# Macaron block: token-shift feed-forward, gated linear attention, second feed-forward, with residuals

A Trainium2 kernel in raw Bass, and a series of changes to it. Each change is traced through the code, then its result is given.

The kernel walks the tokens in `NB` blocks of 512 and keeps all of `xs` in SBUF, with one hand-written program per engine. In the first phase each block gets a layer norm, a token-shifted feed-forward added at half weight, and a second norm followed by the k, v, u and q products; the k-v sums go to `kv_part` and q is saved by DMA to `q_store`. After the per-batch sums, the second phase multiplies the saved q by `kv_bd`, normalizes each head with Newton steps, gates, projects, adds to `xs` and runs the feed-forward again before the store. Products with the weights are formed from high and low float32r parts in three matmuls, and several buffers share bytes, such as `q_out` with `xn["A"]` and `q_blk` with part of `w_hi`. All ordering between engines and DMAs comes from counted semaphores, most of which grow by a fixed amount per block.

## The inputs

The reference program's inputs, by name, type and shape:

~~~text
L0_attn_x: float32 [2, 2048, 256]
L0_attn_Wq: float32 [256, 256]
L0_attn_Wk: float32 [256, 256]
L0_attn_Wv: float32 [256, 256]
L0_attn_Wu: float32 [256, 256]
L0_attn_Wo: float32 [256, 256]
L0_ffn_W_r: float32 [256, 256]
L0_ffn_W_k: float32 [256, 256]
L0_ffn_W_v: float32 [256, 256]
L0_ffn_mu_r: float32 [256]
L0_ffn_mu_k: float32 [256]
~~~

## The kernel

This version passes the check below.

~~~python
from contextlib import ExitStack
import concourse.bass as bass
from concourse import mybir
F32 = mybir.dt.float32
F32R = mybir.dt.float32r
I32 = mybir.dt.int32
ALU = mybir.AluOpType
ACT = mybir.ActivationFunctionType
AX_X = mybir.AxisListType.X
P = 128
D = 256
HALVES = D // P
HEAD = 16
TILES = 4
BLOCK = TILES * P
ROW = TILES * D
BANK = 512
LN_EPS = 1e-5
NORM_EPS = 1e-12
RSQRT_MAGIC = 0x5F3759DF
NEWTON_STEPS = 3
WEIGHTS = ("ffn_k", "ffn_r", "ffn_v", "k", "v", "u", "q", "o")
COL = {name: D * n for n, name in enumerate(WEIGHTS)}
def macaron(nc, x, w_t, mu_r, mu_k, out):
    tokens = x.shape[0]
    batches, seq = 2, tokens // 2
    NB = tokens // BLOCK
    BB = seq // BLOCK
    assert x.shape[1] == D and seq % BLOCK == 0 and NB == batches * BB
    with ExitStack() as ctx:
        def sb(name, shape, dt=F32):
            return ctx.enter_context(nc.sbuf_tensor(name, shape, dt))
        def sem(name):
            return ctx.enter_context(nc.semaphore(name))
        xs = sb("xs", [P, NB * ROW])
        silu_u = sb("silu_u", [P, NB * ROW])
        q_store = sb("q_store", [P, NB * HALVES * BLOCK])
        kv_part = sb("kv_part", [P, NB * D])
        w_raw = silu_u[:, 0:len(WEIGHTS) * HALVES * D].rearrange(
            "p (n c e) -> p n c e", n=len(WEIGHTS), c=HALVES)
        w_hi = sb("w_hi", [P, HALVES, len(WEIGHTS) * D], F32R)
        w_lo = sb("w_lo", [P, HALVES, len(WEIGHTS) * D], F32R)
        mu = sb("mu", [P, 2, HALVES])
        one_mu = sb("one_mu", [P, 2, HALVES])
        ident = sb("ident", [P, P])
        head_mask = sb("head_mask", [P, P])
        keep = sb("keep", [P, 2 * NB])
        minus_half = sb("minus_half", [P, TILES])
        zeros = sb("zeros", [P, TILES])
        wait_here = sb("wait_here", [P, 1])
        stats = {k: sb("stats" + k, [P, TILES, 6]) for k in "AB"}
        meanvar = {k: sb("meanvar" + k, [P, TILES, 2]) for k in "AB"}
        var_eps = {k: sb("var_eps" + k, [P, TILES]) for k in "AB"}
        neg_mean = {k: sb("neg_mean" + k, [P, TILES]) for k in "AB"}
        rstd = {k: sb("rstd" + k, [P, TILES]) for k in "AB"}
        shift = {k: sb("shift" + k, [P, TILES]) for k in "AB"}
        kv_bd = sb("kv_bd", [P, NB * D])
        xn = {"A": sb("xnA", [P, TILES, D]),
              "B": kv_bd[:, 0:ROW].rearrange("p (t d) -> p t d", t=TILES)}
        xt = sb("xt", [P, HALVES, 1 + BLOCK])
        mix = sb("mix", [P, 2, HALVES, BLOCK])
        mix_hi = sb("mix_hi", [P, 2, HALVES, BLOCK], F32R)
        mix_lo = sb("mix_lo", [P, 2, HALVES, BLOCK], F32R)
        act_k = sb("act_k", [P, HALVES, BLOCK])
        act_hi = sb("act_hi", [P, HALVES, BLOCK], F32R)
        act_lo = sb("act_lo", [P, HALVES, BLOCK], F32R)
        gate = sb("gate", [P, 2, BANK])
        x2_hi = sb("x2_hi", [P, HALVES, BLOCK], F32R)
        x2_lo = sb("x2_lo", [P, HALVES, BLOCK], F32R)
        k_tok = kv_bd[:, ROW:2 * ROW].rearrange("p (t d) -> p t d", t=TILES)
        v_tok = sb("v_tok", [P, TILES, D])
        kv_sum = v_tok
        q_out = xn["A"][:].rearrange("p t d -> p (t d)")
        q_blk = w_hi[:, 0, COL["k"]:COL["k"] + HALVES * BLOCK].bitcast(F32)
        squares = kv_part[:, 0:ROW].rearrange("p (n e) -> p n e", n=2)
        heads = ROW // HEAD
        head_ss = sb("head_ss", [P, heads])
        head_half = sb("head_half", [P, heads], I32)
        head_rn = sb("head_rn", [P, heads])
        head_y = sb("head_y", [P, heads])
        head_t = sb("head_t", [P, heads])
        scale_u = v_tok[:].rearrange("p t d -> p (t d)")
        gout = kv_part[:, ROW:2 * ROW].rearrange("p (t d) -> p t d", t=TILES)
        g_hi, g_lo = x2_hi, x2_lo
        ps01 = ctx.enter_context(nc.psum_tensor("ps01", [P, 2, BANK], F32))
        ps23 = ctx.enter_context(nc.psum_tensor("ps23", [P, 2, BANK], F32))
        ps45 = ctx.enter_context(nc.psum_tensor("ps45", [P, 2, BANK], F32))
        ps67 = ctx.enter_context(nc.psum_tensor("ps67", [P, 2, BANK], F32))
        s_x_in = sem("s_x_in")
        s_w_in = [sem(f"s_w_in_{n}") for n in WEIGHTS]
        s_mu_in = sem("s_mu_in")
        s_const = sem("s_const")
        s_keep = sem("s_keep")
        s_w_hi = sem("s_w_hi")
        s_w_lo = sem("s_w_lo")
        s_bn = {k: sem("s_bn" + k) for k in "AB"}
        s_mv = {k: sem("s_mv" + k) for k in "AB"}
        s_pool = {k: sem("s_pool" + k) for k in "AB"}
        s_ln = {k: sem("s_ln" + k) for k in "AB"}
        s_xn = {k: sem("s_xn" + k) for k in "AB"}
        s_t = {k: sem("s_t" + k) for k in "AB"}
        s_halo = sem("s_halo")
        s_xt = sem("s_xt")
        s_prev = sem("s_prev")
        s_mix = sem("s_mix")
        s_mix_hi = sem("s_mix_hi")
        s_klo = sem("s_klo")
        s_rlo = sem("s_rlo")
        s_k = sem("s_k")
        s_r = sem("s_r")
        s_relu_k = sem("s_relu_k")
        s_act_k = sem("s_act_k")
        s_act_hi = sem("s_act_hi")
        s_act_lo = sem("s_act_lo")
        s_gate = sem("s_gate")
        s_f = sem("s_f")
        s_gated = sem("s_gated")
        s_x1 = sem("s_x1")
        s_x2_hi = sem("s_x2_hi")
        s_x2_lo = sem("s_x2_lo")
        s_kv = sem("s_kv")
        s_kv_tok = sem("s_kv_tok")
        s_u = sem("s_u")
        s_sig_u = sem("s_sig_u")
        s_silu = sem("s_silu")
        s_q = sem("s_q")
        s_q_blk = sem("s_q_blk")
        s_q_saved = sem("s_q_saved")
        s_kvs = sem("s_kvs")
        s_kv_part = sem("s_kv_part")
        s_sum = sem("s_sum")
        s_kv_bd = sem("s_kv_bd")
        s_q_back = sem("s_q_back")
        s_o = sem("s_o")
        s_sq = sem("s_sq")
        s_ss = sem("s_ss")
        s_newton = sem("s_newton")
        s_rn = sem("s_rn")
        s_scale_u = sem("s_scale_u")
        s_gout = sem("s_gout")
        s_gt = sem("s_gt")
        s_g_hi = sem("s_g_hi")
        s_g_lo = sem("s_g_lo")
        s_wo = sem("s_wo")
        s_x2 = sem("s_x2")
        s_x3 = sem("s_x3")
        s_out = sem("s_out")
        NEWTON_OPS = 3 + 3 * NEWTON_STEPS - 1
        def row(tile, block, start=0, n=ROW):
            return tile[:, bass.ds(block * ROW + start, n)]
        block = ctx.enter_context(nc.Block())
        @block.sync
        def _(sp):
            def load_x(b):
                sp.dma_start(row(xs, b).rearrange("p (t d) -> p t d", t=TILES),
                             x[bass.ds(b * BLOCK, BLOCK), :].rearrange("(t p) d -> p t d", p=P)
                             ).then_inc(s_x_in, 16)
                sp.wait_ge(s_x_in, (b + 1) * 16)
            def save_q(a):
                sp.wait_ge(s_q_blk, (a + 1) * HALVES)
                sp.dma_start(row(q_store, a), q_out).then_inc(s_q_saved, 16)
            def load_q(j):
                if j == 0:
                    sp.wait_ge(s_q_saved, 16 * NB)
                else:
                    sp.wait_ge(s_o, j * 2)
                sp.dma_start(q_blk, row(q_store, j)).then_inc(s_q_back, 16)
            def store_x(b):
                sp.wait_ge(s_x3, (b + 1) * 2)
                sp.dma_start(out[bass.ds(b * BLOCK, BLOCK), :].rearrange("(t p) d -> p t d", p=P),
                             row(xs, b).rearrange("p (t d) -> p t d", t=TILES)).then_inc(s_out, 16)
            for b in range(NB):
                load_x(b)
            for a in range(NB):
                save_q(a)
            load_q(0)
            load_q(1)
            for j in range(2, NB):
                load_q(j)
                store_x(j - 2)
            store_x(NB - 2)
            store_x(NB - 1)
            sp.wait_ge(s_out, 16 * NB)
        @block.gpsimd
        def _(pool):
            nc.gpsimd.memset(ident[:], 0.0).then_inc(s_const, 1)
            nc.gpsimd.memset(head_mask[:], 1.0 / HEAD).then_inc(s_const, 1)
            nc.gpsimd.memset(minus_half[:], -0.5).then_inc(s_const, 1)
            nc.gpsimd.memset(zeros[:], 0.0).then_inc(s_const, 1)
            pool.wait_ge(s_const, 4)
            nc.gpsimd.affine_select(out=ident[:], in_=ident[:], compare_op=ALU.not_equal, fill=1.0, base=0,
                                    pattern=[[-1, P]], channel_multiplier=1).then_inc(s_const, 1)
            by_head = head_mask[:].rearrange("p (h e) -> p h e", e=HEAD)
            nc.gpsimd.affine_select(out=by_head, in_=by_head, compare_op=ALU.is_ge, fill=0.0, base=0,
                                    pattern=[[-HEAD, P // HEAD], [0, HEAD]],
                                    channel_multiplier=1).then_inc(s_const, 1)
            pool.wait_ge(s_const, 6)
            nc.gpsimd.affine_select(out=by_head, in_=by_head, compare_op=ALU.is_ge, fill=0.0, base=HEAD - 1,
                                    pattern=[[HEAD, P // HEAD], [0, HEAD]],
                                    channel_multiplier=-1).then_inc(s_const, 1)
            def ln_scales(kind, n, first=False):
                pool.wait_ge(s_mv[kind], (n + 1) * TILES)
                nc.gpsimd.tensor_tensor(neg_mean[kind][:], zeros[:], meanvar[kind][:, :, 0],
                                        ALU.subtract).then_inc(s_pool[kind], 1)
                nc.gpsimd.tensor_scalar(var_eps[kind][:], meanvar[kind][:, :, 1], 1.0, LN_EPS,
                                        ALU.mult, ALU.add).then_inc(s_pool[kind], 1)
                pool.wait_ge(s_pool[kind], (n + 1) * 2)
                if not first:
                    pool.wait_ge(s_xn[kind], n * TILES)
                nc.gpsimd.tensor_tensor(rstd[kind][:], var_eps[kind][:], minus_half[:],
                                        ALU.pow).then_inc(s_ln[kind], 1)
                pool.wait_ge(s_ln[kind], n * 2 + 1)
                nc.gpsimd.tensor_tensor(shift[kind][:], neg_mean[kind][:], rstd[kind][:],
                                        ALU.mult).then_inc(s_ln[kind], 1)
            def mix_low(rk, f, s_low, s_used, first=False):
                for h in range(HALVES):
                    pool.wait_ge(s_mix_hi, f * 4 + rk * 2 + h + 1)
                    if not first and h == 0:
                        pool.wait_ge(s_used, f * 2)
                    nc.gpsimd.tensor_tensor(mix_lo[:, rk, h, :], mix[:, rk, h, :],
                                            mix_hi[:, rk, h, :].bitcast(F32),
                                            ALU.subtract).then_inc(s_low, 1)
            def scale_gate(j, first=False):
                pool.wait_ge(s_rn, j + 1)
                if not first:
                    pool.wait_ge(s_gout, j * 2)
                nc.gpsimd.tensor_tensor(scale_u[:].rearrange("p (n e) -> p n e", e=HEAD),
                                        row(silu_u, j).rearrange("p (n e) -> p n e", e=HEAD),
                                        head_rn[:].unsqueeze(2).to_broadcast([P, heads, HEAD]),
                                        ALU.mult).then_inc(s_scale_u, 1)
            def add_ffn2(f):
                b = f - NB
                for n in range(2):
                    pool.wait_ge(s_gated, f * 2 + n + 1)
                    xb = row(xs, b, n * BANK, BANK)
                    nc.gpsimd.tensor_tensor(xb, xb, gate[:, n, :], ALU.add).then_inc(s_x3, 1)
            ln_scales("A", 0, first=True)
            mix_low(1, 0, s_rlo, s_r, first=True)
            ln_scales("A", 1)
            mix_low(1, 1, s_rlo, s_r)
            ln_scales("B", 0, first=True)
            with pool.Fori(1, NB - 1) as i:
                ln_scales("A", i + 1)
                mix_low(1, i + 1, s_rlo, s_r)
                ln_scales("B", i)
            ln_scales("B", NB - 1)
            scale_gate(0, first=True)
            scale_gate(1)
            ln_scales("A", NB)
            mix_low(0, NB, s_klo, s_k)
            mix_low(1, NB, s_rlo, s_r)
            with pool.Fori(2, NB) as j:
                scale_gate(j)
                ln_scales("A", j + (NB - 1))
                mix_low(0, j + (NB - 1), s_klo, s_k)
                mix_low(1, j + (NB - 1), s_rlo, s_r)
                add_ffn2(j + (NB - 2))
            ln_scales("A", 2 * NB - 1)
            mix_low(0, 2 * NB - 1, s_klo, s_k)
            mix_low(1, 2 * NB - 1, s_rlo, s_r)
            add_ffn2(2 * NB - 2)
            add_ffn2(2 * NB - 1)
        @block.scalar
        def _(act):
            for n, name in enumerate(WEIGHTS):
                act.dma_start(w_raw[:, n, :, :], w_t[name].rearrange("(c p) e -> p c e", p=P)
                              ).then_inc(s_w_in[n], 16)
                if n == 0:
                    act.dma_start(mu[:, 0, :], mu_k).then_inc(s_mu_in, 16)
                    act.dma_start(mu[:, 1, :], mu_r).then_inc(s_mu_in, 16)
            def split_weights(lo, hi):
                for n in range(lo, hi):
                    act.wait_ge(s_w_in[n], 16)
                    cols = slice(n * D, (n + 1) * D)
                    nc.scalar.activation(w_hi[:, :, cols], w_raw[:, n, :, :], ACT.Identity,
                                         scale=0.5 if WEIGHTS[n] == "ffn_v" else 1.0).then_inc(s_w_hi, 1)
            def normalize(kind, n, b, first=False, q_saved=0):
                act.wait_ge(s_ln[kind], (n + 1) * 2)
                if not first:
                    act.wait_ge(s_t[kind], n * HALVES)
                if isinstance(q_saved, int) and q_saved == 0:
                    pass
                else:
                    act.wait_ge(s_q_saved, q_saved * 16)
                for t in range(TILES):
                    nc.scalar.activation(xn[kind][:, t, :], row(xs, b, t * D, D), ACT.Identity,
                                         bias=shift[kind][:, t:t + 1],
                                         scale=rstd[kind][:, t:t + 1]).then_inc(s_xn[kind], 1)
            def mix_previous(f, first=False):
                if first:
                    act.wait_ge(s_keep, 3)
                    act.wait_ge(s_keep, 3)
                else:
                    act.wait_ge(s_mix, f * 4)
                    nc.scalar.activation(xt[:, :, 0:1], xt[:, :, BLOCK:BLOCK + 1], ACT.Copy,
                                         scale=keep[:, bass.ds(f, 1)]).then_inc(s_halo, 1)
                    act.wait_ge(s_halo, f * 1)
                for h in range(HALVES):
                    act.wait_ge(s_t["A"], f * 2 + h + 1)
                    nc.scalar.activation(xt[:, h, 1:1 + BLOCK], ps23[:, h, :], ACT.Identity).then_inc(s_xt, 1)
                if not first:
                    act.wait_ge(s_klo, f * 2)
                    act.wait_ge(s_rlo, f * 2)
                for rk in range(2):
                    for h in range(HALVES):
                        act.wait_ge(s_xt, f * 2 + h + 1)
                        nc.scalar.activation(mix[:, rk, h, :], xt[:, h, 0:BLOCK], ACT.Copy,
                                             scale=one_mu[:, rk, h:h + 1]).then_inc(s_prev, 1)
            def mix_high(f, first=False):
                for rk in range(2):
                    if not first:
                        act.wait_ge((s_k, s_r)[rk], f * 2)
                    for h in range(HALVES):
                        act.wait_ge(s_mix, f * 4 + rk * 2 + h + 1)
                        nc.scalar.activation(mix_hi[:, rk, h, :], mix[:, rk, h, :],
                                             ACT.Identity).then_inc(s_mix_hi, 1)
            def square_relu(f, s_added=None, added=0, first=False):
                if not first:
                    act.wait_ge(s_act_lo, f * 2)
                for h in range(HALVES):
                    act.wait_ge(s_k, f * 2 + h + 1)
                    nc.scalar.activation(act_k[:, h, :], ps23[:, h, :], ACT.Relu).then_inc(s_relu_k, 1)
                if not first:
                    act.wait_ge(s_f, f * 2)
                for h in range(HALVES):
                    act.wait_ge(s_relu_k, f * 2 + h + 1)
                    nc.scalar.activation(act_hi[:, h, :], act_k[:, h, :], ACT.Square).then_inc(s_act_hi, 1)
                    nc.scalar.activation(act_k[:, h, :], act_k[:, h, :], ACT.Square).then_inc(s_act_k, 1)
                for n in range(2):
                    act.wait_ge(s_r, f * 2 + n + 1)
                    if s_added is not None and n == 0:
                        act.wait_ge(s_added, added)
                    nc.scalar.activation(gate[:, n, :], ps45[:, n, :], ACT.Sigmoid).then_inc(s_gate, 1)
            def high_of(ps, hi, a, s_from, s_to, s_used, used):
                for h in range(HALVES):
                    act.wait_ge(s_from, a * 2 + h + 1)
                    if used is not None and h == 0:
                        act.wait_ge(s_used, used)
                    nc.scalar.activation(hi[:, h, :], ps[:, h, :], ACT.Identity).then_inc(s_to, 1)
            def keep_kv(a, first=False):
                for t in range(TILES):
                    act.wait_ge(s_kv, a * TILES + t + 1)
                    if not first and t == 0:
                        act.wait_ge(s_kvs, a * 1)
                    nc.scalar.activation(k_tok[:, t, :], ps67[:, t % 2, 0:D], ACT.Relu).then_inc(s_kv_tok, 1)
                    nc.scalar.activation(v_tok[:, t, :], ps67[:, t % 2, D:2 * D],
                                         ACT.Identity).then_inc(s_kv_tok, 1)
            def sigmoid_u(a, first=False):
                for n in range(2):
                    act.wait_ge(s_u, a * 2 + n + 1)
                    if first and n == 0:
                        act.wait_ge(s_w_lo, len(WEIGHTS))
                    nc.scalar.activation(row(silu_u, a, n * BANK, BANK), ps01[:, n, :], ACT.Sigmoid).then_inc(s_sig_u, 1)
            def relu_q(a, ln_used, first=False):
                for h in range(HALVES):
                    act.wait_ge(s_q, a * 2 + h + 1)
                    if h == 0:
                        act.wait_ge(s_t["A"], ln_used * 2)
                        if not first:
                            act.wait_ge(s_q_saved, a * 16)
                    nc.scalar.activation(q_out[:, h * BLOCK:(h + 1) * BLOCK], ps67[:, h, :],
                                         ACT.Relu).then_inc(s_q_blk, 1)
            def square_heads(j, first=False):
                for n in range(2):
                    act.wait_ge(s_o, j * 2 + n + 1)
                    if not first and n == 0:
                        act.wait_ge(s_ss, j * 2)
                    nc.scalar.activation(squares[:, n, :], ps67[:, n, :], ACT.Square,
                                         scale=float(HEAD) ** -0.5).then_inc(s_sq, 1)
            def x2_high(a, first=False):
                high_of(ps01, x2_hi, a, s_t["B"], s_x2_hi, s_q, None if first else a * 2)
            def g_high(j, first=False):
                high_of(ps67, g_hi, j, s_gt, s_g_hi, s_wo, None if first else j * 2)
            split_weights(0, 2)
            normalize("A", 0, 0, first=True)
            mix_previous(0, first=True)
            mix_high(0, first=True)
            split_weights(2, len(WEIGHTS))
            normalize("A", 1, 1)
            square_relu(0, first=True)
            mix_previous(1)
            mix_high(1)
            normalize("B", 0, 0, first=True)
            def phase1(i, first=False, last=False):
                square_relu(i, s_x1, i * 2)
                x2_high(i - 1, first=first)
                if not last:
                    normalize("A", i + 1, i + 1, q_saved=0 if first else i - 1)
                keep_kv(i - 1, first=first)
                if not last:
                    mix_previous(i + 1)
                    mix_high(i + 1)
                sigmoid_u(i - 1, first=first)
                relu_q(i - 1, i + (1 if last else 2), first=first)
                normalize("B", i, i)
            phase1(1, first=True)
            with act.Fori(2, NB - 1) as i:
                phase1(i)
            phase1(NB - 1, last=True)
            x2_high(NB - 1)
            keep_kv(NB - 1)
            sigmoid_u(NB - 1)
            relu_q(NB - 1, NB)
            square_heads(0, first=True)
            g_high(0, first=True)
            square_heads(1)
            normalize("A", NB, 0, q_saved=NB)
            g_high(1)
            mix_previous(NB)
            mix_high(NB)
            def phase2(j, s_added, added):
                square_heads(j)
                normalize("A", j + (NB - 1), j - 1)
                square_relu(j + (NB - 2), s_added, added)
                g_high(j)
                mix_previous(j + (NB - 1))
                mix_high(j + (NB - 1))
            phase2(2, s_x1, 2 * NB)
            with act.Fori(3, NB) as j:
                phase2(j, s_x3, (j - 2) * 2)
            normalize("A", 2 * NB - 1, NB - 1)
            square_relu(2 * NB - 2, s_x3, 2 * (NB - 2))
            mix_previous(2 * NB - 1)
            mix_high(2 * NB - 1)
            square_relu(2 * NB - 1, s_x3, 2 * (NB - 1))
        @block.vector
        def _(dve):
            nc.vector.memset(keep[:], 1.0).then_inc(s_keep, 1)
            nc.vector.memset(xt[:, :, 0:1], 0.0).then_inc(s_keep, 1)
            dve.wait_ge(s_keep, 2)
            nc.vector.memset(keep[:, 0:2 * NB:BB], 0.0).then_inc(s_keep, 1)
            dve.wait_ge(s_mu_in, 32)
            nc.vector.tensor_scalar(one_mu[:], mu[:], -1.0, 1.0, ALU.mult, ALU.add).then_inc(s_keep, 1)
            def split_weights(lo, hi):
                for n in range(lo, hi):
                    dve.wait_ge(s_w_hi, n + 1)
                    cols = slice(n * D, (n + 1) * D)
                    nc.vector.scalar_tensor_tensor(
                        out=w_lo[:, :, cols], in0=w_raw[:, n, :, :],
                        scalar=0.5 if WEIGHTS[n] == "ffn_v" else 1.0,
                        in1=w_hi[:, :, cols].bitcast(F32), op0=ALU.mult, op1=ALU.subtract).then_inc(s_w_lo, 1)
            def ln_stats(kind, n, b, first=False):
                nc.vector.memset(wait_here[:], 0.0)
                for t in range(TILES):
                    nc.vector.bn_stats(stats[kind][:, t, :], row(xs, b, t * D, D)).then_inc(s_bn[kind], 1)
                if not first:
                    dve.wait_ge(s_ln[kind], n * 2)
                dve.wait_ge(s_bn[kind], (n + 1) * TILES)
                nc.vector.memset(wait_here[:], 0.0)
                for t in range(TILES):
                    nc.vector.bn_aggr(meanvar[kind][:, t, :], stats[kind][:, t, :]).then_inc(s_mv[kind], 1)
            def mix_current(rk, f):
                for h in range(HALVES):
                    dve.wait_ge(s_prev, f * 4 + rk * 2 + h + 1)
                    m = mix[:, rk, h, :]
                    nc.vector.scalar_tensor_tensor(out=m, in0=xt[:, h, 1:1 + BLOCK], scalar=mu[:, rk, h:h + 1],
                                                   in1=m, op0=ALU.mult, op1=ALU.add).then_inc(s_mix, 1)
            def k_mix_low(f, first=False):
                for h in range(HALVES):
                    dve.wait_ge(s_mix_hi, f * 4 + h + 1)
                    if not first and h == 0:
                        dve.wait_ge(s_k, f * 2)
                    nc.vector.tensor_tensor(mix_lo[:, 0, h, :], mix[:, 0, h, :],
                                            mix_hi[:, 0, h, :].bitcast(F32), ALU.subtract).then_inc(s_klo, 1)
            def act_low(f, first=False):
                for h in range(HALVES):
                    dve.wait_ge(s_act_k, f * 2 + h + 1)
                    dve.wait_ge(s_act_hi, f * 2 + h + 1)
                    if not first and h == 0:
                        dve.wait_ge(s_f, f * 2)
                    nc.vector.tensor_tensor(act_lo[:, h, :], act_k[:, h, :],
                                            act_hi[:, h, :].bitcast(F32), ALU.subtract).then_inc(s_act_lo, 1)
            def gate_ffn(f):
                for n in range(2):
                    dve.wait_ge(s_f, f * 2 + n + 1)
                    dve.wait_ge(s_gate, f * 2 + n + 1)
                    nc.vector.tensor_tensor(gate[:, n, :], ps45[:, n, :], gate[:, n, :],
                                            ALU.mult).then_inc(s_gated, 1)
            def add_ffn1(f):
                for n in range(2):
                    dve.wait_ge(s_gated, f * 2 + n + 1)
                    xb = row(xs, f, n * BANK, BANK)
                    nc.vector.tensor_tensor(xb, xb, gate[:, n, :], ALU.add).then_inc(s_x1, 1)
            def low_of(ps, hi, lo, a, s_from, s_to):
                for h in range(HALVES):
                    dve.wait_ge(s_from, a * 2 + h + 1)
                    nc.vector.tensor_tensor(lo[:, h, :], ps[:, h, :], hi[:, h, :].bitcast(F32),
                                            ALU.subtract).then_inc(s_to, 1)
            def silu(a):
                for n in range(2):
                    dve.wait_ge(s_sig_u, a * 2 + n + 1)
                    su = row(silu_u, a, n * BANK, BANK)
                    nc.vector.tensor_tensor(su, ps01[:, n, :], su, ALU.mult).then_inc(s_silu, 1)
            def keep_kv_part(a):
                dve.wait_ge(s_kvs, a + 1)
                nc.vector.tensor_copy(kv_part[:, bass.ds(a * D, D)], ps01[:, 0, 0:D]).then_inc(s_kv_part, 1)
            def sum_kv(batch):
                first = batch * BB
                dve.wait_ge(s_kv_part, first + BB)
                for n in range(1, BB):
                    a = kv_part[:, first * D:(first + 1) * D] if n == 1 else kv_sum[:, batch, :]
                    if n > 1:
                        dve.wait_ge(s_sum, batch * (BB - 1) + n - 1)
                    nc.vector.tensor_tensor(kv_sum[:, batch, :], a, kv_part[:, (first + n) * D:(first + n + 1) * D],
                                            ALU.add).then_inc(s_sum, 1)
                dve.wait_ge(s_sum, (batch + 1) * (BB - 1))
                dve.wait_ge(s_const, 7)
                for n in range(BB):
                    nc.vector.tensor_tensor(
                        kv_bd[:, (first + n) * D:(first + n + 1) * D].rearrange("p (h e) -> p h e", h=HALVES),
                        kv_sum[:, batch, :].rearrange("p (h e) -> p h e", h=HALVES),
                        head_mask[:].unsqueeze(1).to_broadcast([P, HALVES, P]), ALU.mult).then_inc(s_kv_bd, 1)
            def head_norms(j, first=False):
                for n in range(2):
                    dve.wait_ge(s_sq, j * 2 + n + 1)
                    nc.vector.tensor_reduce(head_ss[:, n * heads // 2:(n + 1) * heads // 2],
                                            squares[:, n, :].rearrange("p (g e) -> p g e", e=HEAD),
                                            AX_X, ALU.add).then_inc(s_ss, 1)
                dve.wait_ge(s_ss, (j + 1) * 2)
                step = [0]
                def then(ins):
                    step[0] += 1
                    ins.then_inc(s_newton, 1)
                    dve.wait_ge(s_newton, j * NEWTON_OPS + step[0])
                then(nc.vector.tensor_scalar(head_ss[:], head_ss[:], NORM_EPS ** 2, None, ALU.max))
                then(nc.vector.tensor_scalar(head_half[:], head_ss[:].bitcast(I32), 1, None,
                                             ALU.arith_shift_right))
                then(nc.vector.tensor_scalar(head_y[:].bitcast(I32), head_half[:], -1.0, float(RSQRT_MAGIC),
                                             ALU.mult, ALU.add))
                if not first:
                    dve.wait_ge(s_scale_u, j * 1)
                for n in range(NEWTON_STEPS):
                    last = n == NEWTON_STEPS - 1
                    then(nc.vector.tensor_tensor(head_t[:], head_y[:], head_y[:], ALU.mult))
                    then(nc.vector.scalar_tensor_tensor(out=head_t[:], in0=head_t[:], scalar=-0.5,
                                                        in1=head_ss[:], op0=ALU.mult, op1=ALU.mult))
                    y = nc.vector.scalar_tensor_tensor(out=head_rn[:] if last else head_y[:], in0=head_t[:],
                                                       scalar=1.5, in1=head_y[:], op0=ALU.add, op1=ALU.mult)
                    if last:
                        y.then_inc(s_rn, 1)
                    else:
                        then(y)
                assert step[0] == NEWTON_OPS
            def gate_heads(j, first=False):
                dve.wait_ge(s_scale_u, j + 1)
                if not first:
                    dve.wait_ge(s_gt, j * 2)
                for n in range(2):
                    nc.vector.tensor_tensor(gout[:, 2 * n:2 * n + 2, :],
                                            ps67[:, n, :].rearrange("p (t d) -> p t d", t=2),
                                            scale_u[:, n * BANK:(n + 1) * BANK].rearrange("p (t d) -> p t d", t=2),
                                            ALU.mult).then_inc(s_gout, 1)
            def add_attention(j):
                for n in range(2):
                    dve.wait_ge(s_wo, j * 2 + n + 1)
                    xb = row(xs, j, n * BANK, BANK)
                    nc.vector.tensor_tensor(xb, xb, ps01[:, n, :], ALU.add).then_inc(s_x2, 1)
            def stats_of_input(f, first=False):
                dve.wait_ge(s_x_in, (f + 1) * 16)
                ln_stats("A", f, f, first=first)
            def stats_of_x1(a, first=False):
                dve.wait_ge(s_x1, (a + 1) * 2)
                ln_stats("B", a, a, first=first)
            def stats_of_x2(f, b):
                dve.wait_ge(s_x2, (b + 1) * 2)
                ln_stats("A", f, b)
            stats_of_input(0, first=True)
            split_weights(0, 2)
            dve.wait_ge(s_keep, 4)
            mix_current(0, 0)
            k_mix_low(0, first=True)
            mix_current(1, 0)
            split_weights(2, len(WEIGHTS))
            stats_of_input(1)
            act_low(0, first=True)
            mix_current(0, 1)
            k_mix_low(1)
            mix_current(1, 1)
            gate_ffn(0)
            add_ffn1(0)
            stats_of_x1(0, first=True)
            def phase1(i, last=False):
                act_low(i)
                low_of(ps01, x2_hi, x2_lo, i - 1, s_x2_hi, s_x2_lo)
                if not last:
                    stats_of_input(i + 1)
                    mix_current(0, i + 1)
                    k_mix_low(i + 1)
                    mix_current(1, i + 1)
                silu(i - 1)
                gate_ffn(i)
                add_ffn1(i)
                stats_of_x1(i)
                keep_kv_part(i - 1)
            with dve.Fori(1, NB - 1) as i:
                phase1(i)
            phase1(NB - 1, last=True)
            low_of(ps01, x2_hi, x2_lo, NB - 1, s_x2_hi, s_x2_lo)
            silu(NB - 1)
            keep_kv_part(NB - 1)
            sum_kv(0)
            sum_kv(1)
            head_norms(0, first=True)
            gate_heads(0, first=True)
            low_of(ps67, g_hi, g_lo, 0, s_g_hi, s_g_lo)
            head_norms(1)
            add_attention(0)
            stats_of_x2(NB, 0)
            gate_heads(1)
            low_of(ps67, g_hi, g_lo, 1, s_g_hi, s_g_lo)
            mix_current(0, NB)
            mix_current(1, NB)
            def phase2(j):
                head_norms(j)
                add_attention(j - 1)
                stats_of_x2(j + (NB - 1), j - 1)
                gate_heads(j)
                act_low(j + (NB - 2))
                low_of(ps67, g_hi, g_lo, j, s_g_hi, s_g_lo)
                mix_current(0, j + (NB - 1))
                mix_current(1, j + (NB - 1))
                gate_ffn(j + (NB - 2))
            with dve.Fori(2, NB) as j:
                phase2(j)
            add_attention(NB - 1)
            stats_of_x2(2 * NB - 1, NB - 1)
            act_low(2 * NB - 2)
            mix_current(0, 2 * NB - 1)
            mix_current(1, 2 * NB - 1)
            gate_ffn(2 * NB - 2)
            act_low(2 * NB - 1)
            gate_ffn(2 * NB - 1)
        @block.tensor
        def _(pe):
            def product(dst, a_hi, a_lo, b_hi, b_lo, start, stop):
                nc.tensor.matmul(dst, a_hi, b_hi, start=start, stop=False)
                nc.tensor.matmul(dst, a_hi, b_lo, start=False, stop=False)
                return nc.tensor.matmul(dst, a_lo, b_hi, start=False, stop=stop)
            def weight(name, c, start=0, n=D):
                cols = slice(COL[name] + start, COL[name] + start + n)
                return w_hi[:, c, cols], w_lo[:, c, cols]
            def token_rows(hi, lo, c, t):
                cols = slice(t * P, (t + 1) * P)
                return hi[:, c, cols], lo[:, c, cols]
            def to_features(kind, n, ps):
                for h in range(HALVES):
                    for t in range(TILES):
                        if h == 0:
                            pe.wait_ge(s_xn[kind], n * TILES + t + 1)
                        last = nc.tensor.transpose(ps[:, h, t * P:(t + 1) * P],
                                                   xn[kind][:, t, h * P:(h + 1) * P], ident[:])
                    last.then_inc(s_t[kind], 1)
            def transpose_a(f, first=False):
                if not first:
                    pe.wait_ge(s_relu_k, f * 2)
                to_features("A", f, ps23)
            def ffn_k(f):
                for m in range(HALVES):
                    for c in range(HALVES):
                        if m == 0:
                            pe.wait_ge(s_mix_hi, f * 4 + c + 1)
                            pe.wait_ge(s_klo, f * 2 + c + 1)
                        last = product(ps23[:, m, :], *weight("ffn_k", c, m * P, P),
                                       mix_hi[:, 0, c, :], mix_lo[:, 0, c, :], c == 0, c == HALVES - 1)
                    last.then_inc(s_k, 1)
            def by_tiles(ps, hi, lo, name, s_done):
                for t in range(TILES):
                    for c in range(HALVES):
                        last = product(ps[:, t // 2, (t % 2) * D:(t % 2 + 1) * D], *token_rows(hi, lo, c, t),
                                       *weight(name, c), c == 0, c == HALVES - 1)
                    if t % 2:
                        last.then_inc(s_done, 1)
            def ffn_r(f, first=False):
                pe.wait_ge(s_mix_hi, f * 4 + 4)
                pe.wait_ge(s_rlo, f * 2 + 2)
                if not first:
                    pe.wait_ge(s_gated, f * 2)
                by_tiles(ps45, mix_hi[:, 1, :, :], mix_lo[:, 1, :, :], "ffn_r", s_r)
            def ffn_v(f):
                pe.wait_ge(s_act_hi, f * 2 + 2)
                pe.wait_ge(s_act_lo, f * 2 + 2)
                pe.wait_ge(s_gate, f * 2 + 2)
                by_tiles(ps45, act_hi, act_lo, "ffn_v", s_f)
            def transpose_b(a, first=False):
                if not first:
                    pe.wait_ge(s_kv_part, a * 1)
                    pe.wait_ge(s_silu, a * 2)
                to_features("B", a, ps01)
            def kv_of_tokens(a, first=False):
                pe.wait_ge(s_x2_hi, a * 2 + 2)
                pe.wait_ge(s_x2_lo, a * 2 + 2)
                if not first:
                    pe.wait_ge(s_q_blk, a * 2)
                for t in range(TILES):
                    if t >= 2:
                        pe.wait_ge(s_kv_tok, a * 8 + 2 * (t - 1))
                    for c in range(HALVES):
                        last = product(ps67[:, t % 2, :], *token_rows(x2_hi, x2_lo, c, t),
                                       *weight("k", c, 0, 2 * D), c == 0, c == HALVES - 1)
                    last.then_inc(s_kv, 1)
            def u_of_tokens(a):
                by_tiles(ps01, x2_hi, x2_lo, "u", s_u)
            def q_of_tokens(a):
                pe.wait_ge(s_kv_tok, a * 8 + 8)
                for m in range(HALVES):
                    for c in range(HALVES):
                        last = product(ps67[:, m, :], *weight("q", c, m * P, P),
                                       x2_hi[:, c, :], x2_lo[:, c, :], c == 0, c == HALVES - 1)
                    last.then_inc(s_q, 1)
            def sum_kv_of_block(a):
                pe.wait_ge(s_kv_tok, a * 8 + 8)
                pe.wait_ge(s_silu, a * 2 + 1)
                for h in range(HALVES):
                    half = slice(h * P, (h + 1) * P)
                    for t in range(TILES):
                        last = nc.tensor.matmul(ps01[:, 0, half], k_tok[:, t, half], v_tok[:, t, half],
                                                start=(t == 0), stop=(t == TILES - 1))
                last.then_inc(s_kvs, 1)
            def attend(j, kv_ready, first=False):
                pe.wait_ge(s_q_back, (j + 1) * 16)
                pe.wait_ge(s_kv_bd, kv_ready)
                if not first:
                    pe.wait_ge(s_g_lo, j * 2)
                for t in range(TILES):
                    for h in range(HALVES):
                        last = nc.tensor.matmul(
                            ps67[:, t // 2, (t % 2) * D + h * P:(t % 2) * D + (h + 1) * P],
                            q_blk[:, h * BLOCK + t * P:h * BLOCK + (t + 1) * P],
                            kv_bd[:, bass.ds(j * D + h * P, P)], start=True, stop=True)
                    if t % 2:
                        last.then_inc(s_o, 1)
            def transpose_g(j):
                pe.wait_ge(s_gout, j * 2 + 2)
                for h in range(HALVES):
                    for t in range(TILES):
                        last = nc.tensor.transpose(ps67[:, h, t * P:(t + 1) * P],
                                                   gout[:, t, h * P:(h + 1) * P], ident[:])
                    last.then_inc(s_gt, 1)
            def project_out(j, first=False):
                pe.wait_ge(s_g_hi, j * 2 + 2)
                pe.wait_ge(s_g_lo, j * 2 + 2)
                if not first:
                    pe.wait_ge(s_x2, j * 2)
                by_tiles(ps01, g_hi, g_lo, "o", s_wo)
            pe.wait_ge(s_const, 7)
            transpose_a(0, first=True)
            pe.wait_ge(s_w_lo, 2)
            ffn_k(0)
            ffn_r(0, first=True)
            transpose_a(1)
            pe.wait_ge(s_w_lo, len(WEIGHTS))
            ffn_v(0)
            def phase1(i, first=False, last=False):
                ffn_k(i)
                ffn_r(i)
                transpose_b(i - 1, first=first)
                kv_of_tokens(i - 1, first=first)
                if not last:
                    transpose_a(i + 1)
                u_of_tokens(i - 1)
                q_of_tokens(i - 1)
                ffn_v(i)
                sum_kv_of_block(i - 1)
            phase1(1, first=True)
            with pe.Fori(2, NB - 1) as i:
                phase1(i)
            phase1(NB - 1, last=True)
            transpose_b(NB - 1)
            kv_of_tokens(NB - 1)
            u_of_tokens(NB - 1)
            q_of_tokens(NB - 1)
            sum_kv_of_block(NB - 1)
            pe.wait_ge(s_q_blk, 2 * NB)
            attend(0, NB, first=True)
            transpose_g(0)
            attend(1, NB)
            pe.wait_ge(s_kv_part, NB)
            pe.wait_ge(s_silu, 2 * NB)
            project_out(0, first=True)
            transpose_g(1)
            transpose_a(NB)
            with pe.Fori(2, NB) as j:
                attend(j, NB)
                project_out(j - 1)
                ffn_k(j + (NB - 2))
                ffn_r(j + (NB - 2))
                transpose_g(j)
                transpose_a(j + (NB - 1))
                ffn_v(j + (NB - 2))
            project_out(NB - 1)
            ffn_k(2 * NB - 2)
            ffn_r(2 * NB - 2)
            transpose_a(2 * NB - 1)
            ffn_v(2 * NB - 2)
            ffn_k(2 * NB - 1)
            ffn_r(2 * NB - 1)
            ffn_v(2 * NB - 1)
_W = {"ffn_k": "L0_ffn_W_k", "ffn_r": "L0_ffn_W_r", "ffn_v": "L0_ffn_W_v", "k": "L0_attn_Wk",
      "v": "L0_attn_Wv", "u": "L0_attn_Wu", "q": "L0_attn_Wq", "o": "L0_attn_Wo"}
def kernel(**inputs):
    import numpy as np
    import concourse.bacc as bacc
    from concourse.bass_utils import run_bass_kernel_spmd
    nc = bacc.Bacc("TRN2", target_bir_lowering=False, num_devices=1)
    x = np.asarray(inputs["L0_attn_x"])
    arrays = {"x_dram": np.ascontiguousarray(x.reshape(-1, D))}
    for name, given in _W.items():
        arrays[f"w_{name}_dram"] = np.ascontiguousarray(np.asarray(inputs[given]).T)
    for name in ("mu_r", "mu_k"):
        arrays[f"{name}_dram"] = np.ascontiguousarray(np.asarray(inputs[f"L0_ffn_{name}"]).reshape(HALVES, P).T)
    def dram(name):
        return nc.dram_tensor(name, arrays[name].shape, F32, kind="ExternalInput").ap()
    out = nc.dram_tensor("out_dram", arrays["x_dram"].shape, F32, kind="ExternalOutput").ap()
    macaron(nc, dram("x_dram"), {name: dram(f"w_{name}_dram") for name in _W},
            dram("mu_r_dram"), dram("mu_k_dram"), out)
    r = run_bass_kernel_spmd(nc, [arrays], core_ids=[0])
    return r.results[0]["out_dram"].reshape(x.shape)
~~~

## The check

Each version is built for the chip and then run in the instruction-level simulator with its race detector on. The run must end, and the outputs must be finite and agree with the reference within bounds. A version can fail by a data race (a PSUM bank conflict among them), a semaphore race, a deadlock, NaN or inf, wrong values, a read of memory that it has not written, or a refusal by the build. The simulator fills memory that was never written with NaN and refuses most reads of bytes that still belong to an earlier tile.

## Change 1, to the kernel above

~~~diff
--- before.py
+++ after.py
@@ -391,7 +391,7 @@
                     mix_previous(i + 1)
                     mix_high(i + 1)
                 sigmoid_u(i - 1, first=first)
-                relu_q(i - 1, i + (1 if last else 2), first=first)
+                relu_q(i - 1, i + (1 if last else 2))
                 normalize("B", i, i)
             phase1(1, first=True)
             with act.Fori(2, NB - 1) as i:
@@ -440,14 +440,12 @@
                         scalar=0.5 if WEIGHTS[n] == "ffn_v" else 1.0,
                         in1=w_hi[:, :, cols].bitcast(F32), op0=ALU.mult, op1=ALU.subtract).then_inc(s_w_lo, 1)
             def ln_stats(kind, n, b, first=False):
-                nc.vector.memset(wait_here[:], 0.0)
                 for t in range(TILES):
                     nc.vector.bn_stats(stats[kind][:, t, :], row(xs, b, t * D, D)).then_inc(s_bn[kind], 1)
                 if not first:
                     dve.wait_ge(s_ln[kind], n * 2)
-                dve.wait_ge(s_bn[kind], (n + 1) * TILES)
-                nc.vector.memset(wait_here[:], 0.0)
                 for t in range(TILES):
+                    dve.wait_ge(s_bn[kind], n * TILES + t + 1)
                     nc.vector.bn_aggr(meanvar[kind][:, t, :], stats[kind][:, t, :]).then_inc(s_mv[kind], 1)
             def mix_current(rk, f):
                 for h in range(HALVES):
~~~

The change removes both `wait_here` memsets from `ln_stats`, replaces its single `s_bn` wait with one before each `bn_aggr`, and stops passing `first` to `relu_q` in ScalarE's `phase1`. Two things are to be checked: whether every `bn_aggr` reads its `stats` slice only after the matching `bn_stats` has completed, and whether the `s_q_saved` count that each `relu_q` call awaits is reachable at that point.

Each `bn_stats` writes slice `t` of `stats[kind]` and adds 1 to `s_bn[kind]`, four per round. In round `n`, slice `t` therefore brings the count to `n * TILES + t + 1`, the value now awaited in front of `bn_aggr` `t`. The Trainium skill, "PSUM — Partial Sum Buffer", states that engine-attached updates fire on completion and that VectorE's queue is strict FIFO, so a later slice cannot supply that count. The `s_ln` wait still stands ahead of the loop and protects `meanvar`; the deleted memsets wrote only `wait_here`.

The call from `phase1(1, first=True)` has `a` = 0, so its new wait is `s_q_saved` at 0, which holds from the start. Every other `relu_q` call already ran with `first` false. For `a` > 0 the count `a * 16` comes from `save_q(0)` to `save_q(a - 1)`, 16 each. The last of these waits for `s_q_blk` at `2a`, which the `a` earlier `relu_q` calls supplied at two each. SP's preceding `load_x` calls wait only on their own transfers, so the count is reached.

Verdict: it passes the check.

Result: the version passed the check.

## Change 2, to the kernel above

~~~diff
--- before.py
+++ after.py
@@ -173,13 +173,13 @@
                 load_x(b)
             for a in range(NB):
                 save_q(a)
-            load_q(0)
-            load_q(1)
-            for j in range(2, NB):
+            for j in range(3):
                 load_q(j)
-                store_x(j - 2)
-            store_x(NB - 2)
-            store_x(NB - 1)
+            for j in range(3, NB):
+                load_q(j)
+                store_x(j - 3)
+            for b in range(NB - 3, NB):
+                store_x(b)
             sp.wait_ge(s_out, 16 * NB)
         @block.gpsimd
         def _(pool):
@@ -391,7 +391,7 @@
                     mix_previous(i + 1)
                     mix_high(i + 1)
                 sigmoid_u(i - 1, first=first)
-                relu_q(i - 1, i + (1 if last else 2), first=first)
+                relu_q(i - 1, i + (1 if last else 2))
                 normalize("B", i, i)
             phase1(1, first=True)
             with act.Fori(2, NB - 1) as i:
@@ -440,7 +440,6 @@
                         scalar=0.5 if WEIGHTS[n] == "ffn_v" else 1.0,
                         in1=w_hi[:, :, cols].bitcast(F32), op0=ALU.mult, op1=ALU.subtract).then_inc(s_w_lo, 1)
             def ln_stats(kind, n, b, first=False):
-                nc.vector.memset(wait_here[:], 0.0)
                 for t in range(TILES):
                     nc.vector.bn_stats(stats[kind][:, t, :], row(xs, b, t * D, D)).then_inc(s_bn[kind], 1)
                 if not first:
~~~

The change moves `load_q(2)` ahead of the loop, makes stores trail loads by three blocks instead of two, drops the first `wait_here` memset in `ln_stats`, and stops passing `first` to `relu_q` in `phase1`. Two things are to be checked: whether each `load_q` overwrites `q_blk` only after the preceding `attend` has read it, and whether `bn_stats` overwrites `stats` only after the previous round's `bn_aggr` has read it.

For `j` ≥ 1 `load_q(j)` waits for `s_o` at `j * 2`. `attend` adds two per block, the second on its final matmul, and the Trainium skill, "TensorE: Matmul & The Clock Gate", states that matmuls complete in program order. At `2j`, `attend(j - 1)` has read all of `q_blk`. Progress holds too: `store_x(j - 3)` needs `s_x3` at `2(j - 2)`, which GpSimd's iteration `j - 1` supplies. That iteration depends on `attend(j - 1)`, whose load was issued earlier. The stores cover blocks 0 to `NB - 1` once each.

Round `n` of "A" follows `mix_current(0, n - 1)` on VectorE, which waited on `s_prev`. That count comes through `s_xt`, `s_t["A"]`, `s_xn["A"]` and `s_ln["A"]` from GpSimd's wait for `s_mv["A"]` at `4n`, hence from all four earlier `bn_aggr`. Round `n` of "B" follows `low_of` for block `n - 1`, whose `s_x2_hi` comes through `s_t["B"]`, `s_xn["B"]` and `s_ln["B"]` from `s_mv["B"]` at `4n`. `stats` is free both times. The added `relu_q` wait is for 0.

Verdict: it passes the check.

Result: the version passed the check.

## Change 3, to the kernel above

~~~diff
--- before.py
+++ after.py
@@ -186,22 +186,21 @@
             nc.gpsimd.memset(ident[:], 0.0).then_inc(s_const, 1)
             nc.gpsimd.memset(head_mask[:], 1.0 / HEAD).then_inc(s_const, 1)
             nc.gpsimd.memset(minus_half[:], -0.5).then_inc(s_const, 1)
-            nc.gpsimd.memset(zeros[:], 0.0).then_inc(s_const, 1)
-            pool.wait_ge(s_const, 4)
+            pool.wait_ge(s_const, 3)
             nc.gpsimd.affine_select(out=ident[:], in_=ident[:], compare_op=ALU.not_equal, fill=1.0, base=0,
                                     pattern=[[-1, P]], channel_multiplier=1).then_inc(s_const, 1)
             by_head = head_mask[:].rearrange("p (h e) -> p h e", e=HEAD)
             nc.gpsimd.affine_select(out=by_head, in_=by_head, compare_op=ALU.is_ge, fill=0.0, base=0,
                                     pattern=[[-HEAD, P // HEAD], [0, HEAD]],
                                     channel_multiplier=1).then_inc(s_const, 1)
-            pool.wait_ge(s_const, 6)
+            pool.wait_ge(s_const, 5)
             nc.gpsimd.affine_select(out=by_head, in_=by_head, compare_op=ALU.is_ge, fill=0.0, base=HEAD - 1,
                                     pattern=[[HEAD, P // HEAD], [0, HEAD]],
                                     channel_multiplier=-1).then_inc(s_const, 1)
             def ln_scales(kind, n, first=False):
                 pool.wait_ge(s_mv[kind], (n + 1) * TILES)
-                nc.gpsimd.tensor_tensor(neg_mean[kind][:], zeros[:], meanvar[kind][:, :, 0],
-                                        ALU.subtract).then_inc(s_pool[kind], 1)
+                nc.gpsimd.tensor_scalar(neg_mean[kind][:], meanvar[kind][:, :, 0], -1.0, 0.0,
+                                        ALU.mult, ALU.add).then_inc(s_pool[kind], 1)
                 nc.gpsimd.tensor_scalar(var_eps[kind][:], meanvar[kind][:, :, 1], 1.0, LN_EPS,
                                         ALU.mult, ALU.add).then_inc(s_pool[kind], 1)
                 pool.wait_ge(s_pool[kind], (n + 1) * 2)
~~~

The change removes the memset of `zeros` and its `s_const` increment, lowers GpSimd's own two `s_const` waits by one, and computes `neg_mean` with a `tensor_scalar` multiplying by -1.0 and adding 0.0. Two things are to be checked: whether the new `tensor_scalar` gives the negated mean that `shift` needs, and whether every `s_const` wait on every engine names a count that the increments reach.

`neg_mean` becomes `meanvar[kind][:, :, 0]` times -1.0 plus 0.0, the negated mean. It adds one to `s_pool[kind]` as the subtraction did, so `(n + 1) * 2` is still reached before `shift` multiplies `neg_mean` by `rstd`. This place holds.

`s_const` now receives three increments from memsets, two from the first `affine_select` pair and one from the last: 6 in total. GpSimd's waits for 3 and 5 are met. TensorE's first line is still `pe.wait_ge(s_const, 7)`, and 6 is final. `transpose_a(0, first=True)` never starts, so `s_t["A"]` stays 0 and ScalarE stops in `mix_previous(0, first=True)` waiting for 1. `s_prev` stays 0, so VectorE stops in `mix_current(0, 0)` waiting for 1. `s_mix` and `s_mix_hi` stay 0, so GpSimd stops in `mix_low(1, 0, s_rlo, s_r, first=True)` waiting for 3. SP waits in `save_q(0)` for `s_q_blk` at 2. `sum_kv` holds a second unreachable `dve.wait_ge(s_const, 7)`, but it lies after all of `phase1`, so TensorE's is met first.

Verdict: it deadlocks.

Result: the version deadlocked.

~~~text
DeadlockException: Deadlock detected!
simulate(): machine quiescent with 33 timeline(s) still parked — deadlock:
  core 0 I-1165: parked on SemWait { wait: SyncWait { sync_type: semaphore, id: 128, ant_name: Some("s_prev"), wait_mode: sem_ge_imm, wait_value: Some(1), wait_reg: None }, receive_overhead_ns: 7 }
  core 0 I-1167: parked on DeviceAcquire { device: Engine { engine: DVE, component: WAIT_STAGE }, role: OTHER, parts: DeviceParts { mask: 65535, mode: 0 } }
  core 0 I-1169: parked on DeviceAcquire { device: Engine { engine: DVE, component: WAIT_STAGE }, role: OTHER, parts: DeviceParts { mask: 65535, mode: 0 } }
  core 0 I-1171: parked on DeviceAcquire { device: Engine { engine: DVE, component: WAIT_STAGE }, role: OTHER, parts: DeviceParts { mask: 65535, mode: 0 } }
[cut]
~~~
